# A change to a kernel

A Trainium2 kernel in raw Bass. Each change is traced through the code before it is run; then its result is given, and at the end why.

## The inputs

The reference program's inputs, by name, type and shape:

~~~text
x: float32 [4, 256, 256]
ctx_2048: float32 [4, 256, 256]
L0_ffn_gate_w: float32 [64, 256]
L0_ffn_e_bias: float32 [64]
L0_ffn_gate_proj: float32 [64, 176, 256]
L0_ffn_up_proj: float32 [64, 176, 256]
L0_ffn_down_proj: float32 [64, 256, 176]
L0_ffn_shared_gate_w: float32 [352, 256]
L0_ffn_shared_up_w: float32 [352, 256]
L0_ffn_shared_down_w: float32 [256, 352]
~~~

## The kernel

This version passes the check below. Parts that the changes do not touch are left out, as marked.

~~~python
import concourse.bass as bass
from concourse import mybir
from contextlib import ExitStack
def xattn_moe_kernel(
    nc: bass.Bass,
    x: bass.AP,
    ctx_kn: bass.AP,
    gate_kn: bass.AP,
    e_bias: bass.AP,
    w_gu: bass.AP,
    w_down: bass.AP,
    ws_gu: bass.AP,
# ... lines 13 to 16 left out
):
    fp32, bf16, fp16, i32 = mybir.dt.float32, mybir.dt.bfloat16, mybir.dt.float16, mybir.dt.int32
    ALU = mybir.AluOpType
    ACT = mybir.ActivationFunctionType
    X = mybir.AxisListType.X
    P = 128
    T, H = x.shape
    BATCH = ctx_kn.shape[0]
    E = gate_kn.shape[1]
    I = w_down.shape[1]
# ... lines 27 to 32 stand in the diff
    ROW = H + E
    LN_EPS, FP8_MAX, ACT_EPS, W_EPS, SCALE = 1e-5, 448.0, 1e-4, 1e-6, 2.5
    I0, I1 = 96, I - 96
    MAX_SLOTS = (T * TOPK + E * (P - 1)) // P
    R = 4
# ... lines 38 to 43 left out
    with ctx:
        def sb(name, shape, dt=fp32):
            return ctx.enter_context(nc.sbuf_tensor(name, shape, dt))
        def sem(name):
            return ctx.enter_context(nc.semaphore(name))
        ident = sb("ident", [P, P])
        ident_bf = sb("ident_bf", [P, P], bf16)
# ... lines 51 to 54 left out
        tie = sb("tie", [P, NGROUP, NGROUP])
# ... lines 56 to 59 left out
        x_sb = sb("x_sb", [P, C, H])
        c_sb = sb("c_sb", [P, BATCH * KB, H])
        gate_sb = sb("gate_sb", [P, KB, E])
        bias_sb = sb("bias_sb", [P, E])
# ... lines 64 to 66 left out
        stats = sb("stats", [P, C, 6])
        mv = sb("mv", [P, C, 2])
        var_e = sb("var_e", [P, C])
        std = sb("std", [P, C])
        rstd = sb("rstd", [P, C])
        nt = sb("nt", [P, C])
        early = sb("early", [P, 3 * C * H])
        ln = early[:, 0:C * H].rearrange("p (c h) -> p c h", c=C)
        qv = early[:, C * H:2 * C * H]
        qm = early[:, 2 * C * H:3 * C * H]
        xq = sb("xq", [P, C, H], bf16)
        cq = sb("cq", [P, BATCH * KB, H], bf16)
        amax = sb("amax", [P, C * KB])
        qs = sb("qs", [P, C * KB])
        dq = sb("dq", [P, C * KB])
        camax = sb("camax", [P, C * KB])
        cmx = sb("cmx", [16, 1])
        cdiag = sb("cdiag", [16, 16])
# ... lines 85 to 90 stand in the diff
        xfT = sb("xfT", [P, C, KB, P])
        scores = sb("scores", [P, C, E])
        choice = sb("choice", [P, C, E])
        gtop = sb("gtop", [P, C * NGROUP, 8])
        gsc = sb("gsc", [P, C, NGROUP])
        gcmp = sb("gcmp", [P, C, NGROUP, NGROUP])
        geq = sb("geq", [P, C, NGROUP, NGROUP])
        grank = sb("grank", [P, C * NGROUP])
        gmask = sb("gmask", [P, C * NGROUP])
        masked = sb("masked", [P, C, E])
        top8 = sb("top8", [P, C, 8])
        replaced = sb("replaced", [P, C, E])
        mask = sb("mask", [P, C, E])
        mask_bf = sb("mask_bf", [P, C, E], bf16)
# ... lines 105 to 107 left out
        cnt = sb("cnt", [E, 1])
        ntl = sb("ntl", [E, 1])
        ntl_bf = sb("ntl_bf", [E, P], bf16)
        base = sb("base", [P, E])
        cum_col = sb("cum_col", [E, 1])
        pos = sb("pos", [P, C, E])
        pos8 = sb("pos8", [P, C, 8])
        posj = sb("posj", [P, C, 8])
        posp = sb("posp", [P, C, 8])
# ... lines 117 to 123 stand in the diff
        padv = sb("padv", [P, COLS])
        idx_tab = sb("idx_tab", [P, COLS], i32)
        slot_tab = sb("slot_tab", [1, COLS + 1], i32)
        quads_f = sb("quads_f", [1, 2])
        s_silu = sb("s_silu", [P, 2, I])
        s_up = sb("s_up", [P, 2, I])
        s_int = sb("s_int", [P, 2, I])
        s_iT = sb("s_iT", [I0, 2, 2, P])
        s_out = sb("s_out", [P, 2, H])
        fin = sb("fin", [P, C, H])
        gu_ring = sb("gu_ring", [P, R, KB * GU])
        d0_ring = sb("d0_ring", [I0, R, H])
        d1_ring = sb("d1_ring", [I1, R, H])
        rows = sb("rows", [P, R, ROW])
        wcol = sb("wcol", [P, R])
        gidx = sb("gidx", [P, R], i32)
        sidx = sb("sidx", [P, R], i32)
        rT = sb("rT", [P, 2, KB, P])
        silu = sb("silu", [P, 2, I])
        inter = sb("inter", [P, 2, I])
        iT = sb("iT", [I0, 2, 2, P])
        y = sb("y", [P, R, H])
# ... lines 146 to 164 stand in the diff
        acc_in = [sem(f"acc_in{a}") for a in range(2)]
        pool_go = sem("pool_go")
        wcol_ok = sem("wcol_ok")
        gidx_ok, sidx_ok = sem("gidx_ok"), sem("sidx_ok")
        rT_ps, rT_ok, gu_ps, silu_ok, inter_ok, iT_ps, iT_ok, out_ps, y_ok = (
            sem(n) for n in ("rT_ps", "rT_ok", "gu_ps", "silu_ok", "inter_ok", "iT_ps", "iT_ok", "out_ps", "y_ok"))
        acc_ld = [sem(f"acc_ld{c}") for c in range(C)]
        y_sum, done = sem("y_sum"), sem("done")
        block = ctx.enter_context(nc.Block())
        def chunks(dram, cols=None):
            return dram[0:T, 0:(cols or dram.shape[1])].rearrange("(c p) h -> p c h", p=P)
        MADE = 17
        def expert_of(eng, slot):
            return eng.value_load(slot_tab[0:1, bass.ds(slot, 1)], min_val=0, max_val=E - 1)
        def load_gu(eng, e, r):
            eng.dma_start(gu_ring[:, r, :], w_gu[bass.ds(e, 1), :, :].rearrange("a p n -> (a p) n")).then_inc(gu_in[r], 16)
        def load_down(eng, e, r):
            eng.dma_start(d0_ring[:, r, :], w_down[bass.ds(e, 1), 0:I0, :].rearrange("a i h -> (a i) h")).then_inc(d_in[r], 16)
            eng.dma_start(d1_ring[:, r, :], w_down[bass.ds(e, 1), I0:I, :].rearrange("a i h -> (a i) h")).then_inc(d_in[r], 16)
# ... lines 184 to 190 stand in the diff
            pool.indirect_dma_start(
                out=rows[:, r, :], out_offset=None, in_=xfw,
                in_offset=bass.IndirectOffsetOnAxis(ap=gidx[:, r:r + 1], axis=0),
                bounds_check=T + P - 1, oob_is_err=True).then_inc(row_in[r], 16)
        def add_chunk(pool, c):
            pool.wait_ge(sh_outc, c + 1)
            pool.tensor_tensor(fin[:, c, :], s_out[:, c % 2, :], x1[:, c, :], ALU.add).then_inc(sh_fin, 1)
# ... lines 198 to 203 stand in the diff
                act.wait_ge(sh_fin, c - 1)
            act.activation(s_out[:, c % 2, :], OB[c % 2][:, 0:H], ACT.Copy).then_inc(sh_outc, 1)
        def copy_rows(v, e, r, b):
            v.tensor_copy(wcol[:, r:r + 1], rows[:, r, bass.ds(e + H, 1)]).then_inc(wcol_ok, 1)
            v.tensor_copy(rT[:, b, :, :], XT[b][:, 0:H].rearrange("p (k t) -> p k t", k=KB)).then_inc(rT_ok, 1)
        def combine(v, r, count):
            v.wait_ge(silu_ok, count)
            v.wait_ge(wcol_ok, count)
            v.scalar_tensor_tensor(inter[:, r % 2, :], silu[:, r % 2, :], wcol[:, r:r + 1],
                                   GB[r % 2][:, I:GU], ALU.mult, ALU.mult).then_inc(inter_ok, 1)
        def turn(pe, src, b, to):
            pe.transpose(to[0:I0, 0:P], src[:, b, 0:I0], ident[:, :])
# ... lines 216 to 222 stand in the diff
            sp.dma_start(sd0_sb[:, :, :], ws_down[:, 0:I0, :].rearrange("a i h -> i a h")).then_inc(ld_sh, 16)
            sp.dma_start(sd1_sb[:, :, :], ws_down[:, I0:I, :].rearrange("a i h -> i a h")).then_inc(ld_sh, 16)
            sp.wait_ge(made, MADE)
            sp.dma_start(xfw[T:T + P, :], zeros[:, :]).then_inc(rows_st, 16)
            sp.wait_ge(xf_ok, C)
            sp.dma_start(chunks(xfw, H), xf[:, :, :]).then_inc(rows_st, 16)
            sp.wait_ge(cw_ok, 1)
            sp.dma_start(xfw[0:T, H:ROW].rearrange("(c p) h -> p c h", p=P), cw[:, :, :]).then_inc(rows_st, 16)
            sp.wait_ge(tabs_ok, 1)
# ... lines 232 to 236 left out
            with sp.Fori(0, QUADS) as i:
                with sp.If(i < quads):
                    for r in range(R):
                        e = expert_of(sp, i * R + (r + R))
                        sp.wait_ge(gu_ps, i * R + (r + 1))
                        load_gu(sp, e, r)
                        sp.wait_ge(out_ps, i * R + (r + 1))
                        load_down(sp, e, r)
            for r in range(R):
                sp.wait_ge(gu_in[r], quads * 16 + 16)
                sp.wait_ge(d_in[r], quads * 32 + 32)
            for a in range(2):
                sp.wait_ge(acc_in[a], quads * (16 * R // 2) + 32)
            for c in range(C):
                sp.dma_start(y0[:, c, :], acc[0][c * P:(c + 1) * P, :]).then_inc(acc_ld[c], 16)
                sp.dma_start(y1[:, c, :], acc[1][c * P:(c + 1) * P, :]).then_inc(acc_ld[c], 16)
            for c in range(C):
                sp.wait_ge(y_sum, c + 1)
                sp.dma_start(out[c * P:(c + 1) * P, :], y0[:, c, :]).then_inc(done, 16)
            sp.wait_ge(done, 16 * C)
        @block.gpsimd
        def _(pool):
            steps = [0]
            def step(ins):
                steps[0] += 1
                ins.then_inc(made, 1)
            def cut(t, pattern, mult, op, fill):
                pool.affine_select(out=t, in_=t, compare_op=op, fill=fill, base=0, pattern=pattern,
                                   channel_multiplier=mult).then_inc(made, 1)
# ... lines 266 to 279 left out
            cut(tie[:, :, :], [[1, NGROUP], [-1, NGROUP]], 0, ALU.is_gt, 0.0)
            step(pool.iota(iota_row[:, :], pattern=[[1, COLS]], base=0, channel_multiplier=0,
                           allow_small_or_imprecise_dtypes=True))
            step(pool.iota(iota_k[:, :, :], pattern=[[1, COLS], [0, TOPK]], base=0, channel_multiplier=0,
                           allow_small_or_imprecise_dtypes=True))
            step(pool.iota(part_pad[:, :], pattern=[[0, 1]], base=T + 1, channel_multiplier=1,
                           allow_small_or_imprecise_dtypes=True))
            step(pool.iota(token1[:, :], pattern=[[P, C]], base=1, channel_multiplier=1,
                           allow_small_or_imprecise_dtypes=True))
            assert steps[0] == MADE
# ... lines 290 to 306 stand in the diff
                pool.wait_ge(gidx_ok, R + f + 1)
                gather(pool, f)
            quads = quads_of(pool)
            with pool.Fori(0, QUADS) as i:
                with pool.If(i < quads):
                    for r in range(R):
                        pool.wait_ge(rT_ok, i * R + (r + 3))
                        pool.wait_ge(gidx_ok, i * R + (r + AHEAD + 1))
                        gather(pool, (r + 2) % R)
# ... lines 316 to 319 left out
                        pool.indirect_dma_start(
                            out=acc[r % 2], out_offset=bass.IndirectOffsetOnAxis(ap=sidx[:, r:r + 1], axis=0),
                            in_=y[:, r, :], in_offset=None, bounds_check=T + P - 1, oob_is_err=True,
                            compute_op=ALU.add).then_inc(acc_in[r % 2], 16)
            for r in range(R):
                pool.wait_ge(row_in[r], quads * 16 + (32 if r < 2 else 16))
        @block.scalar
        def _(act):
# ... lines 328 to 362 stand in the diff
            quads = quads_of(act)
            with act.Fori(0, QUADS) as i:
                with act.If(i < quads):
                    for r in range(R):
# ... lines 367 to 369 left out
                        act.activation(silu[:, (r + 1) % 2, :], GB[(r + 1) % 2][:, 0:I], ACT.Silu).then_inc(silu_ok, 1)
        @block.vector
        def _(v):
            made_by = [0]
            def step(ins):
                made_by[0] += 1
# ... lines 376 to 505 stand in the diff
            step(v.tensor_scalar(ntl[:, :], cnt[:, :], ROUND, ROUND, ALU.add, ALU.subtract))
            settle()
            v.tensor_copy(ntl_bf[:, :], ntl[:, 0:1].to_broadcast([E, P])).then_inc(ntl_ok, 1)
            v.wait_ge(cum_ps, 1)
            step(v.tensor_scalar(base[:, :], bank[1][:, E:2 * E], float(P), 1.0, ALU.mult, ALU.add))
            step(v.tensor_copy(cum_col[:, :], bank[1][0:E, 2 * E:2 * E + 1]))
            step(v.tensor_scalar(quads_f[:, 0:1], bank[1][0:1, E - 1:E], 1.0 / R, (R - 1.0) / R - 0.375, ALU.mult, ALU.add))
            settle()
            step(v.tensor_tensor(pos[:, :, :], bank[0][:, :].rearrange("p (c e) -> p c e", c=C),
                                 base[:, :].unsqueeze(1).to_broadcast([P, C, E]), ALU.add))
            v.tensor_scalar(slot_ge[:, :], iota_row[0:E, :], cum_col[:, 0:1], None, ALU.is_ge).then_inc(ge_ok, 1)
# ... lines 517 to 531 left out
            for c in range(C):
                v.tensor_tensor(oh_s[:, c, :, :], posj_h[:, c, :].unsqueeze(1).to_broadcast([P, COLS, TOPK]),
                                iota_k[:, :, :], ALU.is_equal).then_inc(ohs_ok, 1)
                v.tensor_tensor(oh_p[:, c, :, :], posp_h[:, c, :].unsqueeze(1).to_broadcast([P, P, TOPK]),
                                iota_k[:, 0:P, :], ALU.is_equal).then_inc(ohp_ok, 1)
# ... lines 537 to 546 left out
            v.tensor_tensor(cw[:, :, :], cw[:, :, :], winv[:, :].unsqueeze(2).to_broadcast([P, C, E]), ALU.mult).then_inc(cw_ok, 1)
            v.wait_ge(slot_ps, 1)
            step(v.tensor_scalar(slot_tab[:, 0:COLS], bank[1][0:1, 256:256 + COLS], E - 1.0, None, ALU.min))
            step(v.tensor_scalar(slot_tab[:, COLS:COLS + 1], quads_f[:, 0:1], ROUND, ROUND, ALU.add, ALU.subtract))
            v.wait_ge(tab_ps, 1)
            step(v.tensor_scalar(padv[:, :], bank[0][:, 0:COLS], 0.0, part_pad[:, 0:1], ALU.is_equal, ALU.mult))
            settle()
            v.scalar_tensor_tensor(idx_tab[:, :], bank[0][:, 0:COLS], -1.0, padv[:, :], ALU.add, ALU.add).then_inc(tabs_ok, 1)
            v.wait_ge(tabs_ok, 1)
# ... lines 556 to 561 stand in the diff
                v.tensor_copy(gidx[:, f:f + 1], idx_tab[:, R + f:R + f + 1]).then_inc(gidx_ok, 1)
            combine(v, 0, 1)
            with v.Fori(0, QUADS) as i:
                with v.If(i < quads):
                    for r in range(R):
# ... lines 567 to 571 left out
                        v.tensor_copy(gidx[:, g:g + 1], idx_tab[:, bass.ds(i * R + (r + AHEAD), 1)]).then_inc(gidx_ok, 1)
# ... lines 573 to 575 left out
                        v.tensor_copy(y[:, r, :], OB[r % 2][:, 0:H]).then_inc(y_ok, 1)
            for c in range(C):
                v.wait_ge(acc_ld[c], 32)
                v.tensor_tensor(y0[:, c, :], y0[:, c, :], y1[:, c, :], ALU.add).then_inc(y_sum, 1)
        @block.tensor
        def _(pe):
            pe.wait_ge(made, MADE)
            pe.wait_ge(camax_ok, 1)
# ... lines 584 to 622 stand in the diff
                ins.then_inc(sh_gu, 1)
            def shared_down(u):
                c, h = u // 2, u % 2
                pe.wait_ge(sh_iTc, u + 1)
                if h == 0 and c >= 2:
                    pe.wait_ge(sh_outc, c - 1)
                pe.matmul(OB[c % 2][:, 0:H], s_iT[0:I0, u % 2, 0, :], sd0_sb[:, h, :], start=(h == 0), stop=False)
                ins = pe.matmul(OB[c % 2][:, 0:H], s_iT[0:I1, u % 2, 1, :], sd1_sb[:, h, :], start=False, stop=(h == 1))
                if h == 1:
                    ins.then_inc(sh_out, 1)
            def shared_unit(u):
                if u + 1 < 2 * C:
                    shared_gu(u + 1)
                if u >= 1:
                    shared_down(u - 1)
# ... lines 638 to 644 stand in the diff
                                  start=(d == 0), stop=(d == c))
                for c in range(C):
                    ins = pe.matmul(bank[1][0:E, 0:1], mask_bf[:, c, :], ones_bf[:, 0:1], start=(c == 0), stop=(c == C - 1))
                ins.then_inc(cnt_ps, 1)
            def cumulate():
                pe.wait_ge(ntl_ok, 1)
                pe.matmul(bank[1][:, 0:2 * E], ntl_bf[:, :], trie_bf[:, :, :].rearrange("p a e -> p (a e)"), start=True, stop=True)
                pe.matmul(bank[1][0:E, 2 * E:2 * E + 1], trie_bf[:, 0, :], ntl_bf[:, 0:1], start=True, stop=True).then_inc(cum_ps, 1)
            def slot_experts():
                pe.wait_ge(ge_ok, 1)
                pe.matmul(bank[1][0:1, 256:256 + COLS], ones_f[0:E, 0:1], slot_ge[:, :], start=True, stop=True).then_inc(slot_ps, 1)
            def places():
                for n in range(C * 8):
                    c = n // 8
                    if n % 8 == 0:
                        pe.wait_ge(ohj_ok, c + 1)
                        pe.wait_ge(ohp_ok, c + 1)
# ... lines 662 to 668 stand in the diff
                shared_unit(u)
                if u in between:
                    between[u]()
            shared_down(2 * C - 1)
            def turn_rows(r, b):
                for k in range(KB):
                    ins = pe.transpose(XT[b][:, k * P:(k + 1) * P], rows[:, r, k * P:(k + 1) * P], ident[:, :])
                ins.then_inc(rT_ps, 1)
            def gate_up(r, b):
                for k in range(KB):
                    ins = pe.matmul(GB[b][:, 0:GU], rT[:, b, k, :], gu_ring[:, r, k * GU:(k + 1) * GU],
                                    start=(k == 0), stop=(k == KB - 1))
                ins.then_inc(gu_ps, 1)
# ... lines 682 to 689 left out
            with pe.Fori(0, QUADS) as i:
                with pe.If(i < quads):
                    for r in range(R):
# ... lines 693 to 703 left out
                        pe.matmul(OB[b][:, 0:H], iT[0:I1, b, 1, :], d1_ring[:, r, :], start=False, stop=True).then_inc(out_ps, 1)
def kernel(x, ctx_2048, L0_ffn_gate_w, L0_ffn_e_bias, L0_ffn_gate_proj, L0_ffn_up_proj, L0_ffn_down_proj,
# ... lines 706 to 735 left out
    ins = [nc.dram_tensor(k, v.shape, mybir.dt.from_np(v.dtype), kind="ExternalInput").ap() for k, v in host.items()]
# ... lines 737 to 742 left out
~~~

## The check

Each version is built for the chip and then run in the instruction-level simulator with its race detector on. The run must end, and the outputs must be finite and agree with the reference within bounds. A version can fail by a data race, a semaphore race, a deadlock, NaN or inf, wrong values, a read of memory that it has not written, or a refusal by the build. The simulator fills memory that was never written with NaN and refuses most reads of bytes that still belong to an earlier tile.

## Change 1, to the kernel above

~~~diff
--- before.py
+++ after.py
@@ -27,6 +27,7 @@
     GU = 2 * I
     C = T // P
     CPB = C // BATCH
+    HC = C // 2
     KB = H // P
     TOPK, NGROUP, TOPG = 8, 8, 4
     GSZ = E // NGROUP
@@ -85,6 +86,10 @@
         cqs = sb("cqs", [P, C * KB])
         cdq = sb("cdq", [P, C * KB])
         dqq = sb("dqq", [P, C, KB, KB])
+        early_c = sb("early_c", [P, 2 * C * H])
+        cv = early_c[:, 0:C * H]
+        cm = early_c[:, C * H:2 * C * H]
+        att = sb("att", [P, 2, H])
         xqT = sb("xqT", [P, C, KB, P], bf16)
         x1 = sb("x1", [P, C, H])
         xf = sb("xf", [P, C, H])
@@ -117,7 +122,7 @@
         posj_h = sb("posj_h", [P, C, 8], fp16)
         posp_h = sb("posp_h", [P, C, 8], fp16)
         iota_k = sb("iota_k", [P, COLS, TOPK], fp16)
-        oh_p = sb("oh_p", [P, C, P, TOPK], fp16)
+        oh_p = early_c[:, 0:C * P * TOPK // 2].bitcast(fp16).rearrange("p (c q k) -> p c q k", c=C, k=TOPK)
         oh_s = early[:, 0:C * 8 * COLS // 2].bitcast(fp16).rearrange("p (c j k) -> p c j k", c=C, k=TOPK)
         oh_j = sb("oh_j", [P, C, COLS, TOPK], fp16)
         slot_ge = sb("slot_ge", [E, COLS])
@@ -146,19 +151,22 @@
         y0, y1 = x_sb, c_sb
         bank = [ctx.enter_context(nc.psum_tensor(f"bank{b}", [P, 512], fp32)) for b in range(8)]
         XT, GB, IT, OB = bank[0:2], bank[2:4], bank[4:6], bank[6:8]
-        ld_x, ld_c, ld_gate, ld_bias, ld_sh = (sem(n) for n in ("ld_x", "ld_c", "ld_gate", "ld_bias", "ld_sh"))
+        ld_x = [sem(f"ld_x{h}") for h in range(2)]
+        ld_c, ld_gate, ld_bias, ld_sh = (sem(n) for n in ("ld_c", "ld_gate", "ld_bias", "ld_sh"))
+        cqs_ok, dqq_ok = sem("cqs_ok"), sem("dqq_ok")
         made = sem("made")
         dve = sem("dve")
         ln_var, ln_std = sem("ln_var"), sem("ln_std")
-        camax_ok, camaxT_ok, cmx_ok, cbc_ok = (sem(n) for n in ("camax_ok", "camaxT_ok", "cmx_ok", "cbc_ok"))
+        camax_ok, camaxT_ok, cmx_v, cmx_ok, cbc_ok = (sem(n) for n in ("camax_ok", "camaxT_ok", "cmx_v", "cmx_ok", "cbc_ok"))
+        cv_ok, cm_ok, cq_ok, t_ok, tx_ok = (sem(n) for n in ("cv_ok", "cm_ok", "cq_ok", "t_ok", "tx_ok"))
         xq_ok, xqT_ps, xqT_ok, att_ps, att_used = (sem(n) for n in ("xq_ok", "xqT_ps", "xqT_ok", "att_ps", "att_used"))
         xf_ok, xfT_ps, xfT_ok, logit_ps, score_ok = (sem(n) for n in ("xf_ok", "xfT_ps", "xfT_ok", "logit_ps", "score_ok"))
         mask_ok, cnt_ps, ntl_ok, cum_ps = (sem(n) for n in ("mask_ok", "cnt_ps", "ntl_ok", "cum_ps"))
         ohs_ok, ohj_ok, ohp_ok = (sem(n) for n in ("ohs_ok", "ohj_ok", "ohp_ok"))
         tab_ps, ge_ok, slot_ps, tabs_ok = (sem(n) for n in ("tab_ps", "ge_ok", "slot_ps", "tabs_ok"))
         rows_st, cw_ok, zero_ok = sem("rows_st"), sem("cw_ok"), sem("zero_ok")
-        sh_gu, sh_act, sh_int, sh_iT, sh_iTc, sh_out, sh_outc, sh_fin = (
-            sem(n) for n in ("sh_gu", "sh_act", "sh_int", "sh_iT", "sh_iTc", "sh_out", "sh_outc", "sh_fin"))
+        sh_gu, sh_act, sh_up, sh_int, sh_iT, sh_iTc, sh_out, sh_outc, sh_fin = (
+            sem(n) for n in ("sh_gu", "sh_act", "sh_up", "sh_int", "sh_iT", "sh_iTc", "sh_out", "sh_outc", "sh_fin"))
         row_in = [sem(f"row_in{r}") for r in range(R)]
         gu_in = [sem(f"gu_in{r}") for r in range(R)]
         d_in = [sem(f"d_in{r}") for r in range(R)]
@@ -184,7 +192,7 @@
         def quads_of(eng):
             return eng.value_load(slot_tab[0:1, COLS:COLS + 1], min_val=1, max_val=QUADS)
         ONE_HOTS_AT = {8: [0, 1, 2], 9: [3, 4, 5], 10: [6, 7]}
-        FIRST_ROWS_AT = 12
+        VECTOR_FROM = 12
         def gather(pool, r):
             pool.wait_ge(rows_st, 48)
             pool.sem_inc(pool_go, 1)
@@ -198,6 +206,9 @@
         def copy_iT(eng, to, b):
             eng.activation(to[0:I0, b, 0, :], IT[b][0:I0, 0:P], ACT.Copy)
             return eng.activation(to[0:I1, b, 1, :], IT[b][0:I1, P:2 * P], ACT.Copy)
+        def vector_out(v, c):
+            v.wait_ge(sh_out, c + 1)
+            v.tensor_tensor(fin[:, c, :], OB[c % 2][:, 0:H], x1[:, c, :], ALU.add).then_inc(sh_fin, 1)
         def shared_out(act, c):
             act.wait_ge(sh_out, c + 1)
             if c >= 2:
@@ -216,7 +227,9 @@
             return pe.transpose(to[0:I1, P:2 * P], src[:, b, I0:I], ident[:, :])
         @block.sync
         def _(sp):
-            sp.dma_start(x_sb[:, :, :], chunks(x)).then_inc(ld_x, 16)
+            for h in range(2):
+                sp.dma_start(x_sb[:, h * HC:(h + 1) * HC, :],
+                             x[h * HC * P:(h + 1) * HC * P, :].rearrange("(c p) n -> p c n", p=P)).then_inc(ld_x[h], 16)
             sp.dma_start(gate_sb[:, :, :], gate_kn.rearrange("(k p) e -> p k e", p=P)).then_inc(ld_gate, 16)
             sp.dma_start(bias_sb[:, :], e_bias.partition_broadcast(P)).then_inc(ld_bias, 16)
             sp.dma_start(sgu_sb[:, :, :], ws_gu.rearrange("a p n -> p a n")).then_inc(ld_sh, 16)
@@ -290,17 +303,25 @@
             for a in range(2):
                 pool.dma_start(acc[a][T:T + P, :], zeros[:, 0:H]).then_inc(acc_in[a], 16)
             pool.dma_start(chunks(acc[1]), zeros[:, 0:H].unsqueeze(1).to_broadcast([P, C, H])).then_inc(acc_in[1], 16)
-            for u in range(2 * C):
-                pool.wait_ge(sh_act, 2 * (u + 1))
+            pool.wait_ge(cv_ok, C * KB)
+            pool.wait_ge(cm_ok, 1)
+            pool.tensor_tensor(cv[:, :], cv[:, :], cm[:, :], ALU.add).then_inc(cq_ok, 1)
+            pool.wait_ge(cq_ok, 1)
+            pool.tensor_tensor(cq[:, :, :].rearrange("p a n -> p (a n)"), cv[:, :], cm[:, :], ALU.subtract).then_inc(cq_ok, 1)
+            for c in range(C):
+                pool.wait_ge(t_ok, KB * (c + 1))
+                pool.tensor_tensor(att[:, c % 2, :], att[:, c % 2, :], x_sb[:, c, :], ALU.add).then_inc(tx_ok, 1)
+            for u in range(VECTOR_FROM):
+                pool.wait_ge(sh_act, u + 1)
+                pool.wait_ge(sh_up, u + 1)
                 pool.tensor_tensor(s_int[:, u % 2, :], s_silu[:, u % 2, :], s_up[:, u % 2, :], ALU.mult).then_inc(sh_int, 1)
                 if u % 2 == 0 and u >= 4:
                     add_chunk(pool, u // 2 - 2)
-                if u == FIRST_ROWS_AT:
-                    for r in range(R):
-                        pool.wait_ge(gidx_ok, r + 1)
-                        gather(pool, r)
-            add_chunk(pool, C - 2)
-            add_chunk(pool, C - 1)
+            add_chunk(pool, VECTOR_FROM // 2 - 2)
+            for r in range(R):
+                pool.wait_ge(gidx_ok, r + 1)
+                gather(pool, r)
+            add_chunk(pool, VECTOR_FROM // 2 - 1)
             pool.wait_ge(sh_fin, C)
             pool.dma_start(chunks(acc[0]), fin[:, :, :]).then_inc(acc_in[0], 16)
             for f in range(2):
@@ -328,35 +349,51 @@
             act.dma_start(c_sb[:, :, :], ctx_kn.rearrange("b (k p) n -> p (b k) n", p=P)).then_inc(ld_c, 16)
             act.wait_ge(ln_var, 1)
             act.activation(std[:, :], var_e[:, :], ACT.Sqrt).then_inc(ln_std, 1)
-            for b in range(2):
-                act.wait_ge(xqT_ps, b + 1)
-                act.activation(xqT[:, 4 * b:4 * b + 4, :, :], bank[2 + b][:, :].bitcast(bf16).rearrange(
-                    "p (c k t) -> p c k t", c=4, k=KB), ACT.Copy).then_inc(xqT_ok, 1)
-            act.wait_ge(ln_var, 2)
-            act.activation(std[:, :], var_e[:, :], ACT.Sqrt).then_inc(ln_std, 1)
-            for b in range(C // 2):
-                act.wait_ge(xfT_ps, b + 1)
-                act.activation(xfT[:, 2 * b:2 * b + 2, :, :], bank[b][:, :].rearrange(
-                    "p (c k t) -> p c k t", c=2, k=KB), ACT.Copy).then_inc(xfT_ok, 1)
-            act.wait_ge(logit_ps, 1)
-            act.activation(scores[:, :, :], bank[4][:, :].rearrange("p (c e) -> p c e", c=C), ACT.Sigmoid).then_inc(score_ok, 1)
+            act.wait_ge(cqs_ok, 1)
+            act.wait_ge(ld_c, 16)
+            for s in range(C * KB):
+                a, n = s // KB, s % KB
+                act.activation(cv[:, s * P:(s + 1) * P], c_sb[:, a, n * P:(n + 1) * P], ACT.Copy,
+                               scale=cqs[:, s:s + 1]).then_inc(cv_ok, 1)
+            act.wait_ge(dqq_ok, CPB)
+            for h in range(2):
+                act.wait_ge(xqT_ps, h + 1)
+                act.activation(xqT[:, h * HC:(h + 1) * HC, :, :], bank[2 + h][:, :].bitcast(bf16).rearrange(
+                    "p (c k t) -> p c k t", c=HC, k=KB), ACT.Copy).then_inc(xqT_ok, 1)
+                for c in range(h * HC, (h + 1) * HC):
+                    act.wait_ge(att_ps, 2 * c + 1)
+                    if c >= 2:
+                        act.wait_ge(att_used, c - 1)
+                    for n in range(KB):
+                        act.activation(att[:, c % 2, n * P:(n + 1) * P], bank[4 + c % 2][:, n * P:(n + 1) * P], ACT.Copy,
+                                       scale=dqq[:, c, 0, n:n + 1]).then_inc(t_ok, 1)
+            for h in range(2):
+                act.wait_ge(ln_var, 2 + h)
+                act.activation(std[:, h * HC:(h + 1) * HC], var_e[:, h * HC:(h + 1) * HC], ACT.Sqrt).then_inc(ln_std, 1)
+            for h in range(2):
+                for b in range(h * HC // 2, (h + 1) * HC // 2):
+                    act.wait_ge(xfT_ps, b + 1)
+                    act.activation(xfT[:, 2 * b:2 * b + 2, :, :], bank[b][:, :].rearrange(
+                        "p (c k t) -> p c k t", c=2, k=KB), ACT.Copy).then_inc(xfT_ok, 1)
+                act.wait_ge(logit_ps, h + 1)
+                act.activation(scores[:, h * HC:(h + 1) * HC, :], bank[4 + h][:, 0:HC * E].rearrange(
+                    "p (c e) -> p c e", c=HC), ACT.Sigmoid).then_inc(score_ok, 1)
             for u in range(2 * C):
                 act.wait_ge(sh_gu, u + 1)
                 if u >= 2:
                     act.wait_ge(sh_int, u - 1)
                 act.activation(s_silu[:, u % 2, :], GB[u % 2][:, 0:I], ACT.Silu).then_inc(sh_act, 1)
-                act.activation(s_up[:, u % 2, :], GB[u % 2][:, I:GU], ACT.Copy).then_inc(sh_act, 1)
+                if u < VECTOR_FROM:
+                    act.activation(s_up[:, u % 2, :], GB[u % 2][:, I:GU], ACT.Copy).then_inc(sh_up, 1)
                 act.wait_ge(sh_iT, u + 1)
                 copy_iT(act, s_iT, u % 2).then_inc(sh_iTc, 1)
-                if u % 2 == 0 and u >= 4:
+                if u % 2 == 0 and 4 <= u < VECTOR_FROM + 2:
                     shared_out(act, u // 2 - 2)
                 if u in ONE_HOTS_AT:
                     for c in ONE_HOTS_AT[u]:
                         act.wait_ge(ohs_ok, c + 1)
                         act.activation(oh_j[:, c, :, :], oh_s[:, c, :, :], ACT.Copy,
                                        scale=token1[:, c:c + 1]).then_inc(ohj_ok, 1)
-            shared_out(act, C - 2)
-            shared_out(act, C - 1)
             act.wait_ge(gu_ps, 1)
             act.activation(silu[:, 0, :], GB[0][:, 0:I], ACT.Silu).then_inc(silu_ok, 1)
             act.wait_ge(tabs_ok, 1)
@@ -376,130 +413,156 @@
                 ins.then_inc(dve, 1)
             def settle():
                 v.wait_ge(dve, made_by[0])
-            def norm_stats(src, n):
-                for c in range(C):
+            def norm_stats(src, c0, c1):
+                for c in range(c0, c1):
                     step(v.bn_stats(stats[:, c, :], src[:, c, :]))
                 settle()
-                for c in range(C):
+                for c in range(c0, c1):
                     step(v.bn_aggr(mv[:, c, :], stats[:, c, :]))
                 settle()
-                v.tensor_scalar(var_e[:, :], mv[:, :, 1], LN_EPS, None, ALU.add).then_inc(ln_var, 1)
+                v.tensor_scalar(var_e[:, c0:c1], mv[:, c0:c1, 1], LN_EPS, None, ALU.add).then_inc(ln_var, 1)
+            def norm_rstd(c0, c1, n):
+                cs = slice(c0, c1)
                 v.wait_ge(ln_var, n)
                 v.wait_ge(ln_std, n)
-                step(v.reciprocal(rstd[:, :], std[:, :]))
-                settle()
-                step(v.tensor_tensor(nt[:, :], rstd[:, :], rstd[:, :], ALU.mult))
-                settle()
-                step(v.tensor_tensor(nt[:, :], nt[:, :], var_e[:, :], ALU.mult))
-                settle()
-                step(v.tensor_scalar(nt[:, :], nt[:, :], -0.5, 1.5, ALU.mult, ALU.add))
-                settle()
-                step(v.tensor_tensor(rstd[:, :], rstd[:, :], nt[:, :], ALU.mult))
+                step(v.reciprocal(rstd[:, cs], std[:, cs]))
+                settle()
+                step(v.tensor_tensor(nt[:, cs], rstd[:, cs], rstd[:, cs], ALU.mult))
+                settle()
+                step(v.scalar_tensor_tensor(nt[:, cs], nt[:, cs], -0.5, var_e[:, cs], ALU.mult, ALU.mult))
+                settle()
+                step(v.scalar_tensor_tensor(rstd[:, cs], nt[:, cs], 1.5, rstd[:, cs], ALU.add, ALU.mult))
                 settle()
             def normalise(dst, src, c):
                 return v.tensor_scalar(dst[:, c, :], src[:, c, :], mv[:, c, 0:1], rstd[:, c:c + 1],
                                        ALU.subtract, ALU.mult)
-            def quantise(dst, src, scale):
-                seg = "p (s n) -> p s n"
-                step(v.tensor_tensor(qv[:, :].rearrange(seg, n=P), src, scale.unsqueeze(2).to_broadcast([P, C * KB, P]), ALU.mult))
-                settle()
-                step(v.tensor_scalar(qm[:, :].bitcast(i32), qv[:, :].bitcast(i32), 0x7F800000, None, ALU.bitwise_and))
-                settle()
-                step(v.tensor_scalar(qm[:, :], qm[:, :], 2.0 ** -6, 1.5 * 2.0 ** 20, ALU.max, ALU.mult))
-                settle()
-                step(v.tensor_tensor(qv[:, :], qv[:, :], qm[:, :], ALU.add))
-                settle()
-                return v.tensor_tensor(dst, qv[:, :].rearrange(seg, n=P), qm[:, :].rearrange(seg, n=P), ALU.subtract)
-            def scales(src, floor, mul, div):
+            def magnitude(to, of):
+                step(v.tensor_scalar(to.bitcast(i32), of.bitcast(i32), 0x7F800000, None, ALU.bitwise_and))
+                settle()
+                return v.tensor_scalar(to, to, 2.0 ** -6, 1.5 * 2.0 ** 20, ALU.max, ALU.mult)
+            def scales(src, floor, mul, div, to):
                 step(v.tensor_scalar(div[:, :], src, floor, None, ALU.max))
                 settle()
                 step(v.reciprocal(mul[:, :], div[:, :]))
                 settle()
-                step(v.tensor_scalar(mul[:, :], mul[:, :], FP8_MAX, None, ALU.mult))
-                step(v.tensor_scalar(div[:, :], div[:, :], 1.0 / FP8_MAX, None, ALU.mult))
-                settle()
+                v.tensor_scalar(mul[:, :], mul[:, :], FP8_MAX, None, ALU.mult).then_inc(to, 1)
+                v.tensor_scalar(div[:, :], div[:, :], 1.0 / FP8_MAX, None, ALU.mult).then_inc(to, 1)
+            for h in range(2):
+                v.wait_ge(ld_x[h], 16)
+                for c in range(h * HC, (h + 1) * HC):
+                    step(v.bn_stats(stats[:, c, :], x_sb[:, c, :]))
+            settle()
+            for c in range(C):
+                step(v.bn_aggr(mv[:, c, :], stats[:, c, :]))
+            settle()
+            v.tensor_scalar(var_e[:, :], mv[:, :, 1], LN_EPS, None, ALU.add).then_inc(ln_var, 1)
             v.wait_ge(ld_c, 16)
             v.tensor_reduce(camax[:, :], c_sb[:, :, :].rearrange("p a (n m) -> p (a n) m", m=P), X, ALU.max,
                             apply_absolute_value=True).then_inc(camax_ok, 1)
+            norm_rstd(0, C, 1)
+            for c in range(HC):
+                step(normalise(ln, x_sb, c))
             v.wait_ge(camaxT_ok, 1)
-            step(v.tensor_reduce(cmx[:, :], bank[0][0:16, 0:P], X, ALU.max))
-            settle()
+            v.tensor_reduce(cmx[:, :], bank[0][0:16, 0:P], X, ALU.max).then_inc(cmx_v, 1)
+            v.wait_ge(cmx_v, 1)
             v.tensor_scalar(cdiag[:, :], ident[0:16, 0:16], cmx[:, 0:1], None, ALU.mult).then_inc(cmx_ok, 1)
+            for c in range(HC, C):
+                step(normalise(ln, x_sb, c))
             v.wait_ge(cbc_ok, 1)
-            scales(bank[1][:, 0:C * KB], W_EPS, cqs, cdq)
-            step(quantise(cq[:, :, :].rearrange("p a (n m) -> p (a n) m", m=P),
-                          c_sb[:, :, :].rearrange("p a (n m) -> p (a n) m", m=P), cqs[:, :]))
-            v.wait_ge(ld_x, 16)
-            norm_stats(x_sb, 1)
-            for c in range(C):
-                step(normalise(ln, x_sb, c))
-            settle()
-            step(v.tensor_reduce(amax[:, :], ln[:, :, :].rearrange("p c (k m) -> p (c k) m", m=P), X, ALU.max,
-                                 apply_absolute_value=True))
-            settle()
-            scales(amax[:, :], ACT_EPS, qs, dq)
-            quantise(xq[:, :, :].rearrange("p c (k m) -> p (c k) m", m=P),
-                     ln[:, :, :].rearrange("p c (k m) -> p (c k) m", m=P), qs[:, :]).then_inc(xq_ok, 1)
+            scales(bank[1][:, 0:C * KB], W_EPS, cqs, cdq, cqs_ok)
+            ln_seg = ln.rearrange("p c (k m) -> p (c k) m", m=P)
+            step(v.tensor_reduce(amax[:, :], ln_seg, X, ALU.max, apply_absolute_value=True))
+            settle()
+            scales(amax[:, :], ACT_EPS, qs, dq, dve)
+            made_by[0] += 2
+            settle()
+            for h in range(2):
+                ss, es = slice(h * C, (h + 1) * C), slice(h * HC * H, (h + 1) * HC * H)
+                step(v.tensor_tensor(qv[:, es].rearrange("p (s n) -> p s n", n=P), ln_seg[:, ss, :],
+                                     qs[:, ss].unsqueeze(2).to_broadcast([P, C, P]), ALU.mult))
+                settle()
+                step(magnitude(qm[:, es], qv[:, es]))
+                settle()
+                step(v.tensor_tensor(qv[:, es], qv[:, es], qm[:, es], ALU.add))
+                settle()
+                v.tensor_tensor(xq[:, h * HC:(h + 1) * HC, :].rearrange("p c n -> p (c n)"), qv[:, es], qm[:, es],
+                                ALU.subtract).then_inc(xq_ok, 1)
+                if h == 0:
+                    v.wait_ge(cv_ok, C * KB)
+                    magnitude(cm[:, :], cv[:, :]).then_inc(cm_ok, 1)
+            v.wait_ge(cqs_ok, 2)
             for h in range(CPB):
-                step(v.tensor_tensor(
+                v.tensor_tensor(
                     dqq[:, h::CPB, :, :], dq[:, :].rearrange("p (c k) -> p c k", k=KB)[:, h::CPB, :].unsqueeze(3)
-                    .to_broadcast([P, BATCH, KB, KB]), cdq[:, :].rearrange("p (b k n) -> p b k n", b=BATCH, k=KB), ALU.mult))
-            settle()
-            for c in range(C):
-                v.wait_ge(att_ps, c + 1)
-                ps = bank[4 + c % 4][:, :].rearrange("p (k n) -> p k n", k=KB)
-                for k in range(KB):
-                    for n in range(KB):
-                        cols = slice(n * P, (n + 1) * P)
-                        ins = v.scalar_tensor_tensor(x1[:, c, cols], ps[:, k, cols], dqq[:, c, k, n:n + 1],
-                                                     (x_sb if k == 0 else x1)[:, c, cols], ALU.mult, ALU.add)
-                        if (k, n) == (KB - 1, KB - 1):
-                            ins.then_inc(att_used, 1)
-                        else:
-                            step(ins)
-                    if k == 0:
-                        settle()
+                    .to_broadcast([P, BATCH, KB, KB]), cdq[:, :].rearrange("p (b k n) -> p b k n", b=BATCH, k=KB),
+                    ALU.mult).then_inc(dqq_ok, 1)
+            v.wait_ge(dqq_ok, CPB)
+            def attend(c):
+                v.wait_ge(att_ps, 2 * c + 2)
+                v.wait_ge(tx_ok, c + 1)
+                for n in range(KB):
+                    cols = slice(n * P, (n + 1) * P)
+                    ins = v.scalar_tensor_tensor(x1[:, c, cols], bank[6 + c % 2][:, cols], dqq[:, c, 1, n:n + 1],
+                                                 att[:, c % 2, cols], ALU.mult, ALU.add)
+                    if n == KB - 1:
+                        ins.then_inc(att_used, 1)
+                    else:
+                        step(ins)
+            for c in range(HC):
+                attend(c)
+            v.wait_ge(att_used, HC)
+            settle()
+            norm_stats(x1, 0, HC)
+            attend(HC)
+            norm_rstd(0, HC, 2)
+            for c in range(HC):
+                normalise(xf, x1, c).then_inc(xf_ok, 1)
+            for c in range(HC + 1, C):
+                attend(c)
             v.wait_ge(att_used, C)
             settle()
-            norm_stats(x1, 2)
-            for c in range(C):
+            norm_stats(x1, HC, C)
+            norm_rstd(HC, C, 3)
+            for c in range(HC, C):
                 normalise(xf, x1, c).then_inc(xf_ok, 1)
-            v.wait_ge(score_ok, 1)
             v.wait_ge(ld_bias, 16)
-            step(v.tensor_tensor(choice[:, :, :], scores[:, :, :], bias_sb[:, :].unsqueeze(1).to_broadcast([P, C, E]), ALU.add))
-            settle()
-            for c in range(C):
-                for g in range(NGROUP):
-                    step(v.max(gtop[:, c * NGROUP + g, :], choice[:, c, g * GSZ:(g + 1) * GSZ]))
-            settle()
-            step(v.tensor_tensor(gsc[:, :, :].rearrange("p c g -> p (c g)"), gtop[:, :, 0], gtop[:, :, 1], ALU.add))
-            settle()
-            shape = [P, C, NGROUP, NGROUP]
-            other, own = gsc[:, :, :].unsqueeze(2).to_broadcast(shape), gsc[:, :, :].unsqueeze(3).to_broadcast(shape)
-            step(v.tensor_tensor(gcmp[:, :, :, :], other, own, ALU.is_gt))
-            step(v.tensor_tensor(geq[:, :, :, :], other, own, ALU.is_equal))
-            settle()
-            step(v.tensor_tensor(geq[:, :, :, :], geq[:, :, :, :], tie[:, :, :].unsqueeze(1).to_broadcast(shape), ALU.mult))
-            settle()
-            step(v.tensor_tensor(gcmp[:, :, :, :], gcmp[:, :, :, :], geq[:, :, :, :], ALU.add))
-            settle()
-            step(v.tensor_reduce(grank[:, :], gcmp[:, :, :, :].rearrange("p c g o -> p (c g) o"), X, ALU.add))
-            settle()
-            step(v.tensor_scalar(gmask[:, :], grank[:, :], float(TOPG), None, ALU.is_lt))
-            settle()
-            step(v.tensor_tensor(masked[:, :, :].rearrange("p c (g s) -> p (c g) s", s=GSZ),
-                                 choice[:, :, :].rearrange("p c (g s) -> p (c g) s", s=GSZ),
-                                 gmask[:, :].unsqueeze(2).to_broadcast([P, C * NGROUP, GSZ]), ALU.mult))
-            settle()
-            for c in range(C):
-                step(v.max(top8[:, c, :], masked[:, c, :]))
-            settle()
-            for c in range(C):
-                step(v.match_replace(replaced[:, c, :], top8[:, c, :], masked[:, c, :], -3.0e38))
-            settle()
-            v.tensor_tensor(mask_bf[:, :, :], replaced[:, :, :], masked[:, :, :], ALU.not_equal).then_inc(mask_ok, 1)
-            step(v.tensor_tensor(mask[:, :, :], replaced[:, :, :], masked[:, :, :], ALU.not_equal))
-            settle()
+            for h in range(2):
+                cs, gs = slice(h * HC, (h + 1) * HC), slice(h * HC * NGROUP, (h + 1) * HC * NGROUP)
+                v.wait_ge(score_ok, h + 1)
+                step(v.tensor_tensor(choice[:, cs, :], scores[:, cs, :], bias_sb[:, :].unsqueeze(1).to_broadcast([P, HC, E]), ALU.add))
+                settle()
+                for c in range(h * HC, (h + 1) * HC):
+                    for g in range(NGROUP):
+                        step(v.max(gtop[:, c * NGROUP + g, :], choice[:, c, g * GSZ:(g + 1) * GSZ]))
+                settle()
+                step(v.tensor_tensor(gsc[:, cs, :].rearrange("p c g -> p (c g)"), gtop[:, gs, 0], gtop[:, gs, 1], ALU.add))
+                settle()
+                shape = [P, HC, NGROUP, NGROUP]
+                other, own = gsc[:, cs, :].unsqueeze(2).to_broadcast(shape), gsc[:, cs, :].unsqueeze(3).to_broadcast(shape)
+                step(v.tensor_tensor(gcmp[:, cs, :, :], other, own, ALU.is_gt))
+                step(v.tensor_tensor(geq[:, cs, :, :], other, own, ALU.is_equal))
+                settle()
+                step(v.tensor_tensor(geq[:, cs, :, :], geq[:, cs, :, :], tie[:, :, :].unsqueeze(1).to_broadcast(shape), ALU.mult))
+                settle()
+                step(v.tensor_tensor(gcmp[:, cs, :, :], gcmp[:, cs, :, :], geq[:, cs, :, :], ALU.add))
+                settle()
+                step(v.tensor_reduce(grank[:, gs], gcmp[:, cs, :, :].rearrange("p c g o -> p (c g) o"), X, ALU.add))
+                settle()
+                step(v.tensor_scalar(gmask[:, gs], grank[:, gs], float(TOPG), None, ALU.is_lt))
+                settle()
+                step(v.tensor_tensor(masked[:, cs, :].rearrange("p c (g s) -> p (c g) s", s=GSZ),
+                                     choice[:, cs, :].rearrange("p c (g s) -> p (c g) s", s=GSZ),
+                                     gmask[:, gs].unsqueeze(2).to_broadcast([P, HC * NGROUP, GSZ]), ALU.mult))
+                settle()
+                for c in range(h * HC, (h + 1) * HC):
+                    step(v.max(top8[:, c, :], masked[:, c, :]))
+                settle()
+                for c in range(h * HC, (h + 1) * HC):
+                    step(v.match_replace(replaced[:, c, :], top8[:, c, :], masked[:, c, :], -3.0e38))
+                settle()
+                v.tensor_tensor(mask_bf[:, cs, :], replaced[:, cs, :], masked[:, cs, :], ALU.not_equal).then_inc(mask_ok, 1)
+                step(v.tensor_tensor(mask[:, cs, :], replaced[:, cs, :], masked[:, cs, :], ALU.not_equal))
+                settle()
             v.wait_ge(cnt_ps, 1)
             step(v.tensor_scalar(cnt[:, :], bank[1][0:E, 0:1], 1.0 / P, (P - 1.0) / P - HALF, ALU.mult, ALU.add))
             settle()
@@ -556,6 +619,12 @@
             for r in range(R):
                 v.tensor_copy(gidx[:, r:r + 1], idx_tab[:, r:r + 1]).then_inc(gidx_ok, 1)
             quads = quads_of(v)
+            for u in range(VECTOR_FROM, 2 * C):
+                v.wait_ge(sh_act, u + 1)
+                v.tensor_tensor(s_int[:, u % 2, :], s_silu[:, u % 2, :], GB[u % 2][:, I:GU], ALU.mult).then_inc(sh_int, 1)
+                if u % 2 == 0 and u > VECTOR_FROM:
+                    vector_out(v, u // 2 - 1)
+            vector_out(v, C - 1)
             for f in range(2):
                 v.wait_ge(rT_ps, f + 1)
                 copy_rows(v, expert_of(v, f), f, f)
@@ -584,39 +653,49 @@
             pe.transpose(bank[0][0:16, 0:P], camax[:, :], ident[:, :]).then_inc(camaxT_ok, 1)
             pe.wait_ge(cmx_ok, 1)
             pe.matmul(bank[1][:, 0:16], ones_f[0:16, :], cdiag[:, :], start=True, stop=True).then_inc(cbc_ok, 1)
-            pe.wait_ge(xq_ok, 1)
+            pe.wait_ge(cq_ok, 2)
+            for h in range(2):
+                pe.wait_ge(xq_ok, h + 1)
+                to = bank[2 + h][:, :].bitcast(bf16).rearrange("p (c k t) -> p c k t", c=HC, k=KB)
+                for c in range(HC):
+                    for k in range(KB):
+                        ins = pe.transpose(to[:, c, k, :], xq[:, h * HC + c, k * P:(k + 1) * P], ident_bf[:, :])
+                ins.then_inc(xqT_ps, 1)
             for c in range(C):
-                to = bank[2 + c // 4][:, :].bitcast(bf16).rearrange("p (c k t) -> p c k t", c=4, k=KB)
+                pe.wait_ge(xqT_ok, c // HC + 1)
+                if c >= 2:
+                    pe.wait_ge(att_used, c - 1)
                 for k in range(KB):
-                    ins = pe.transpose(to[:, c % 4, k, :], xq[:, c, k * P:(k + 1) * P], ident_bf[:, :])
-                if c % 4 == 3:
-                    ins.then_inc(xqT_ps, 1)
-            for c in range(C):
-                pe.wait_ge(xqT_ok, c // 4 + 1)
-                if c >= 4:
-                    pe.wait_ge(att_used, c - 3)
-                for k in range(KB):
-                    ins = pe.matmul(bank[4 + c % 4][:, k * H:(k + 1) * H], xqT[:, c, k, :],
-                                    cq[:, (c // CPB) * KB + k, :], start=True, stop=True)
-                ins.then_inc(att_ps, 1)
-            for c in range(C):
-                pe.wait_ge(xf_ok, c + 1)
-                for k in range(KB):
-                    at = ((c % 2) * KB + k) * P
-                    ins = pe.transpose(bank[c // 2][:, at:at + P], xf[:, c, k * P:(k + 1) * P], ident[:, :])
-                if c % 2:
-                    ins.then_inc(xfT_ps, 1)
-            pe.wait_ge(ld_gate, 16)
-            for c in range(C):
-                pe.wait_ge(xfT_ok, c // 2 + 1)
-                for k in range(KB):
-                    ins = pe.matmul(bank[4][:, c * E:(c + 1) * E], xfT[:, c, k, :], gate_sb[:, k, :],
-                                    start=(k == 0), stop=(k == KB - 1))
-            ins.then_inc(logit_ps, 1)
+                    pe.matmul(bank[4 + 2 * k + c % 2][:, 0:H], xqT[:, c, k, :],
+                              cq[:, (c // CPB) * KB + k, :], start=True, stop=True).then_inc(att_ps, 1)
+            def turn_normalised(h):
+                for c in range(h * HC, (h + 1) * HC):
+                    pe.wait_ge(xf_ok, c + 1)
+                    for k in range(KB):
+                        at = ((c % 2) * KB + k) * P
+                        ins = pe.transpose(bank[c // 2][:, at:at + P], xf[:, c, k * P:(k + 1) * P], ident[:, :])
+                    if c % 2:
+                        ins.then_inc(xfT_ps, 1)
+            def logits(h):
+                pe.wait_ge(ld_gate, 16)
+                for c in range(h * HC, (h + 1) * HC):
+                    pe.wait_ge(xfT_ok, c // 2 + 1)
+                    at = (c - h * HC) * E
+                    for k in range(KB):
+                        ins = pe.matmul(bank[4 + h][:, at:at + E], xfT[:, c, k, :], gate_sb[:, k, :],
+                                        start=(k == 0), stop=(k == KB - 1))
+                ins.then_inc(logit_ps, 1)
+            for h in range(2):
+                turn_normalised(h)
+                logits(h)
             def shared_gu(u):
                 c, h = u // 2, u % 2
                 if u >= 2:
-                    pe.wait_ge(sh_act, 2 * (u - 1))
+                    if u - 2 < VECTOR_FROM:
+                        pe.wait_ge(sh_up, u - 1)
+                        pe.wait_ge(sh_act, u - 1)
+                    else:
+                        pe.wait_ge(sh_int, u - 1)
                 for k in range(KB):
                     ins = pe.matmul(GB[u % 2][:, 0:GU], xfT[:, c, k, :], sgu_sb[:, h, k * GU:(k + 1) * GU],
                                     start=(k == 0), stop=(k == KB - 1))
@@ -638,7 +717,7 @@
                 pe.wait_ge(sh_int, u + 1)
                 turn(pe, s_int, u % 2, IT[u % 2]).then_inc(sh_iT, 1)
             def counts():
-                pe.wait_ge(mask_ok, 1)
+                pe.wait_ge(mask_ok, 2)
                 for c in range(C):
                     for d in range(c + 1):
                         pe.matmul(bank[0][:, c * E:(c + 1) * E], (tri_bf if d == c else ones_bf)[:, :], mask_bf[:, d, :],
@@ -662,7 +741,6 @@
                     ins = pe.matmul(bank[0][:, 0:COLS], oh_p[:, c, :, n % 8], oh_j[:, c, :, n % 8], start=(n == 0), stop=(n == C * 8 - 1))
                 ins.then_inc(tab_ps, 1)
             pe.wait_ge(ld_sh, 48)
-            pe.wait_ge(score_ok, 1)
             shared_gu(0)
             between = {4: counts, 5: cumulate, 6: slot_experts, 11: places}
             for u in range(2 * C):
~~~

### Trace

1. Hunks in order.
   - Constants: `HC = C // 2`.
   - Buffers: new `early_c` with views `cv`, `cm`; new `att` (2 slots); `oh_p` becomes a view of `early_c`.
   - Semaphores: `ld_x` split in two; new `cqs_ok`, `dqq_ok`, `cmx_v`, `cv_ok`, `cm_ok`, `cq_ok`, `t_ok`, `tx_ok`, `sh_up`.
   - `FIRST_ROWS_AT` becomes `VECTOR_FROM`; new `vector_out`; the `x` load is halved.
   - Pool: quantises context into `cq`, adds `x_sb` to `att`, does shared units 0 to 11 only.
   - Scalar: writes `cv`, evacuates k=0 attention from banks 4/5, runs Sqrt and sigmoid by halves, `s_up` only for u < 12.
   - Vector: norms by halves, `attend`, routing by halves, shared units from 12 on.
   - Tensor: attention goes to banks 4 to 7 by k and parity; logits by halves in banks 4 and 5; `shared_gu` waits changed; `mask_ok` 2; the `score_ok` wait is dropped.

2. Sizes. The old code put `xqT[:, 4 * b:4 * b + 4]` in for b in 0, 1, and `ONE_HOTS_AT` runs to c = 7, so C = 8 and HC = 4. The old attention wrote `bank[...][:, k * H:(k + 1) * H]` and viewed all 512 columns as `(k n)`, so KB*H = 512; with H = 128*KB this gives KB = 2, H = 256. `early_c` has 2*8*256 = 4096 fp32 columns. `oh_p` needs 8*128*8/2 = 4096. It fits exactly. SBUF changes by +16384 (`early_c`) + 2048 (`att`) - 16384 (`oh_p`), so +2 KiB and a few bytes; the total cannot be formed with parts left out.

3. Context quantisation. Does scalar read `cqs` before it is complete? `act.wait_ge(cqs_ok, 1)` follows the increment on the `mul` write, the first of the two in `scales`. Scalar then makes 16 writes of `cv`, each incrementing `cv_ok`. Vector waits `cv_ok` 16, masks into `cm`, settles, clamps, increments `cm_ok`. Pool waits 16 and 1, adds, waits on its own `cq_ok` 1, subtracts into `cq`, `cq_ok` = 2. Pool operands are SBUF only. The wait on its own semaphore covers the rule on different Q7 cores. Tensor waits `cq_ok` 2. Closed.

4. Activation quantisation. `ln` for c = 4..7 is written just before `scales(bank[1]...)`. Is it settled before the `amax` reduce? The first `settle()` inside `scales` waits for `made_by[0]`, which counts those steps. The second `scales` increments `dve` twice and `made_by[0] += 2` matches it. Closed.

5. Can the first `attend` be reached? Vector issues `xq` h=0 (`xq_ok` 1), waits for `cv_ok`, which scalar gives after `cqs_ok` alone, then h=1, then `dqq_ok` reaches CPB. Tensor needs `cq_ok` 2 and `xq_ok`, then gives `xqT_ps` 1 and 2. Scalar gives `xqT_ok` 1. Tensor writes banks 4 and 6 for c=0 (`att_ps` 1, 2), banks 5 and 7 for c=1 (3, 4). Scalar c=0 waits `att_ps` 1, makes `t_ok` 2; pool waits 2, gives `tx_ok` 1; vector `attend(0)` waits `att_ps` 2 and `tx_ok` 1, gives `att_used` 1. No cycle here.

6. Middle trips. Tensor c=2 and scalar c=2 each wait `att_used` 1; c=3 waits 2. Scalar then takes h=1, giving `xqT_ok` 2, which tensor needs at c=4. Tensor c=4 also needs `att_used` 3, from `attend(2)`. Scalar c=4 needs 3 as well. After `attend(0)` to `attend(3)` `att_used` = 4. That also passes `v.wait_ge(att_used, HC)`.

7. Vector continues with `norm_stats(x1, 0, HC)`, whose last instruction raises `ln_var` to 2. Then `attend(HC)`, that is c=4: `att_ps` 10 and `tx_ok` 5. Tensor reaches c=4 with 3 ≤ 4, scalar too. So `attend(4)` completes and `att_used` = 5.

8. The next vector line is `norm_rstd(0, HC, 2)`, with `v.wait_ge(ln_var, 2)` met and `v.wait_ge(ln_std, n)` with n = 2. Who raises `ln_std` to 2? The first Sqrt gave 1. The second is in scalar's loop `act.wait_ge(ln_var, 2 + h)` / `act.activation(std[:, h * HC:(h + 1) * HC], ...)`, placed after the whole nest over h and c. Does scalar get through that nest with `att_used` = 5?
   - c=5 waits `att_used` 4: met.
   - c=6 waits `att_used` 5: met.
   - c=7 waits `att_used` c - 1 = 6: not met.

9. Can anything else raise `att_used` to 6? Its only increment is in `attend`, once per call, at `n == KB - 1`. The sixth call is `attend(5)`, in `for c in range(HC + 1, C): attend(c)`, which stands after `norm_rstd(0, HC, 2)` in vector's stream. So vector waits for scalar's second Sqrt, and scalar waits for vector's sixth `attend`. Tensor adds a second arm: its c=7 has `pe.wait_ge(att_used, c - 1)`, also 6, so `att_ps` stops at 14, while scalar's c=7 first waits `att_ps` 15. Scalar would be held even without its own `att_used` wait.

10. Is the count off by one somewhere that would free it? Scalar's requirement at c is c - 1, that is `attend(0)` to `attend(c - 2)`; the slot `att[:, c % 2, :]` was last used by c - 2, so the number is the intended one. Vector has run c = 0..4, five calls. Had it run `attend(5)` before `norm_rstd`, the nest would drain. As printed, five calls against six needed is the same on every schedule, since waits on an engine's stream are taken in program order.

11. Is some race met earlier? `att` slot reuse at c ≥ 2 is held by `att_used`, whose increment follows `tx_ok`. Bank 4 is rewritten at c=2 after `attend(0)`, which waited `tx_ok` 1, which follows scalar's `t_ok`; bank 6 is covered by `att_used` itself. `x_sb` is only read between its load and the stall. `camax`'s transposed row in bank 0 is read before `cmx_ok`. Nothing open is found before the stall.

12. Later places, briefly. The dropped `score_ok` wait: the shared transposes into bank 4 wait `sh_int`, which follows `sh_act`, which stands behind both sigmoids on scalar's strict FIFO queue as the Trainium skill gives it. `oh_p` over `early_c` is written after routing, behind pool's last read of `cv` through `cq_ok` and the attention chain. The handover of `sh_int` from pool at u=11 to vector at u=12 is ordered by `sh_iT` 12 and `sh_act` 13. None of these is reached.

13. Weighing: one certain fault, a cycle between vector at `ln_std` 2, scalar at c=7 and tensor at c=7, met on every schedule. The forecast is a deadlock in the attention phase, with `att_used` stuck at 5 and `ln_std` at 1.

Verdict before the run: it deadlocks (chance of passing: 2 in 100).

### Result

The version deadlocked.

~~~text
DeadlockException: Deadlock detected!
simulate(): machine quiescent with 34 timeline(s) still parked — deadlock:
  core 0 I-1005: parked on SemWait { wait: SyncWait { sync_type: semaphore, id: 111, ant_name: Some("ln_std"), wait_mode: sem_ge_imm, wait_value: Some(2), wait_reg: None }, receive_overhead_ns: 7 }
  core 0 I-1575: parked on SemWait { wait: SyncWait { sync_type: semaphore, id: 126, ant_name: Some("att_used"), wait_mode: sem_ge_imm, wait_value: Some(6), wait_reg: None }, receive_overhead_ns: 29 }
[cut]
~~~

## Trying a fix

Steps 8 to 10 found it: `I-1005` waits for `ln_std` 2, `I-1575` for `att_used` 6; the rest is cut. Six `attend` calls must precede `norm_rstd`. Likewise `shared_out` stops at chunk 4 while pool's last `add_chunk` needs `sh_outc` 6; its bound must admit u = 14.

~~~diff
--- before.py
+++ after.py
@@ -388,5 +388,5 @@
                 act.wait_ge(sh_iT, u + 1)
                 copy_iT(act, s_iT, u % 2).then_inc(sh_iTc, 1)
-                if u % 2 == 0 and 4 <= u < VECTOR_FROM + 2:
+                if u % 2 == 0 and 4 <= u <= VECTOR_FROM + 2:
                     shared_out(act, u // 2 - 2)
                 if u in ONE_HOTS_AT:
@@ -514,9 +514,10 @@
             settle()
             norm_stats(x1, 0, HC)
-            attend(HC)
+            for c in range(HC, C - 2):
+                attend(c)
             norm_rstd(0, HC, 2)
             for c in range(HC):
                 normalise(xf, x1, c).then_inc(xf_ok, 1)
-            for c in range(HC + 1, C):
+            for c in range(C - 2, C):
                 attend(c)
             v.wait_ge(att_used, C)
~~~

With `attend(4)` and `attend(5)` ahead of `norm_rstd`, `att_used` reaches 6, so tensor and scalar finish c = 7 and the second Sqrt raises `ln_std`. Scalar's u = 14 now copies chunk 5, which releases pool and tensor's `shared_down(14)`. No buffer grows. The remaining risk is the mixed `sh_fin` increments from pool and vector, and the left-out lines; a pass is likely. Chance of passing: 83 in 100.

The patched version passed the check.

The run confirms that the machine drains with both bounds changed; it was not on a chip, and neither hunk was tested alone. The patch cures the fault. "Six `attend` calls must precede `norm_rstd`" is too strong: scalar's first-half Sqrt could instead go inside its nest after c = 5, where `att_used` 4 suffices. Given up: the first half's `norm_rstd` now also stands behind `attend(5)`; it already waited for a Sqrt placed after scalar's whole nest.

## Why change 1 failed

The deciding rule is that each engine's stream takes its waits in program order. The earlier kernel ran every attention chunk before `norm_stats(x1, 2)`, and made its last two `shared_out` calls after the loop. A chip would hang too, because the waits themselves cannot be satisfied; the Trainium skill's hang page lists an unsatisfiable set of semaphore waits as a usual cause.

The trace in hindsight. Step 8 decided it, with step 9 adding the tensor arm; their counts hold. Step 10's remark that the nest drains once `attend(5)` runs before `norm_rstd` agrees with the patched version.

Step 13 is false in "one certain fault": the printed code holds a second. `4 <= u < VECTOR_FROM + 2` takes even u from 4 to 12, so `shared_out` serves chunks 0 to 4 and `sh_outc` stops at 5. `add_chunk(pool, VECTOR_FROM // 2 - 1)` and tensor's `shared_down` at c = 7 both need 6. Step 12 passed over this range. The second stall was not run; the patched version admits u = 14, which adds chunk 5. Step 2 is false in "and a few bytes": by the printed shapes `early_c` and `att` less the old `oh_p` come to exactly 2 KiB per partition, which has no part in the stall.

Buffer-reuse doubts closed in steps 11 and 12 are not settled by the deadlock; the patched version, which runs through those places, passed the check.

To carry over. When work is split into halves and interleaved across engines, count for each wait how many producer calls stand before it in the other engine's stream, and check that the increment it needs is not behind a loop awaiting later calls. When units move to another engine, recount the shortened loop's last trip against every remaining wait on its semaphore.
